# A change to a kernel

A Trainium2 kernel in raw Bass. Each change is traced through the code before it is run; then its result is given, and at the end why.

## The inputs

From the reference program:

~~~python
kernel_name = 'mk_vit_tower_d1_tok_img256_r4_2e78d6'
~~~

The reference program's inputs, by name, type and shape:

~~~text
x: float32 [4, 64, 64, 64]
L0_tok_qkv_w: float32 [192, 64]
L0_tok_qkv_b: float32 [192]
L0_tok_proj_w: float32 [64, 64]
L0_tok_proj_b: float32 [64]
L0_attn_norm_w: float32 [64]
L0_attn_in_proj_w: float32 [256, 64]
L0_attn_conv_w: float32 [128, 1, 4]
L0_attn_conv_b: float32 [128]
L0_attn_A_log: float32 [128, 16]
L0_attn_projB_w: float32 [16, 128]
L0_attn_projC_w: float32 [16, 128]
L0_attn_projDelta_w: float32 [128, 128]
L0_attn_projDelta_b: float32 [128]
L0_attn_D: float32 [128]
L0_attn_out_proj_w: float32 [64, 128]
L0_ffn_router_w1: float32 [64, 32]
L0_ffn_router_b1: float32 [32]
L0_ffn_router_w2: float32 [32, 6]
L0_ffn_router_b2: float32 [6]
L0_ffn_expert_w1: float32 [6, 64, 64]
L0_ffn_expert_b1: float32 [6, 64]
L0_ffn_expert_w2: float32 [6, 64, 64]
L0_ffn_expert_b2: float32 [6, 64]
L0_ffn_expert_w3: float32 [6, 64, 64]
L0_ffn_expert_b3: float32 [6, 64]
~~~

## The kernel

This version passes the check below. Parts that the changes do not touch are left out, as marked.

~~~python
from contextlib import ExitStack
import numpy as np
import concourse.bass as bass
from concourse import mybir
F32 = mybir.dt.float32
F32R = mybir.dt.float32r
ALU = mybir.AluOpType
ACT = mybir.ActivationFunctionType
X_AXIS = mybir.AxisListType.X
B, IMG, C = 4, 64, 64
HEADS, HD, WIN = 8, 8, 8
L = IMG * IMG
CH = 1024
NCH = B * L // CH
PER_IMAGE = L // CH
BAND = 512
NW = IMG // WIN
# ... lines 18 to 20 left out
E, EP, RH = 6, 3, 32
LN_EPS = 1e-5
RMS_EPS = 1.1920929e-07
SCALE = HD ** -0.5
KEPT = [("ident", 128), ("wq", 128), ("wq2", 128), ("wk", 128), ("wk2", 128), ("wv", 128), ("bias_qk", 4),
        ("cos", 64), ("sin", 64), ("wp", 128), ("conv_b", 1), ("delta_b", 1),
# ... lines 27 to 36 stand in the diff
    for name, n in plan:
        out[name] = (at, at + n)
        at += n
    return out, at
# ... lines 41 to 46 stand in the diff
A_USES += [(f"T{_w}", 1) for _w in range(NW)] + [("oT", 0), ("proj", 1)]
# ... lines 48 to 57 stand in the diff
class Signal:
    def __init__(self, sem, per):
        self.sem, self.per = sem, per
    def at(self, chunk, k):
        value = chunk * self.per + k
        return max(value, 0) if isinstance(value, int) else value
class Use:
    def __init__(self, bank, filled, drained, index):
        self.bank, self.index = bank, index
        self.fills, self.drains = filled, drained
        self.filled, self.drained = filled.sem, drained.sem
    def opens(self, chunk):
        return self.drains.at(chunk, self.index)
    def full(self, chunk):
        return self.fills.at(chunk, self.index + 1)
    def empty(self, chunk):
        return self.drains.at(chunk, self.index + 1)
def tower(nc, x, packed, select, out):
    with ExitStack() as ctx:
        def sb(name, shape, dt=F32):
            return ctx.enter_context(nc.sbuf_tensor(name, shape, dt))
        def sem(name):
            return ctx.enter_context(nc.semaphore(name))
        def sig(name, per):
            return Signal(sem(name), per)
        psum = [ctx.enter_context(nc.psum_tensor(f"bank{i}", [128, 512], F32)) for i in range(8)]
        decay_ps, b_ps, y_ps = psum[0:2], psum[2], psum[3]
        def bank_uses(stage, uses, first):
            count = [sum(b == bank for _, b in uses) for bank in range(max(b for _, b in uses) + 1)]
            signals = [(Signal(sem(f"{stage}_filled{b}"), n), Signal(sem(f"{stage}_drained{b}"), n))
                       for b, n in enumerate(count)]
            return {name: Use(psum[first + b], *signals[b], [n for n, x in uses if x == b].index(name))
                    for name, b in uses}
# ... lines 91 to 101 stand in the diff
        a_neg = sb("a_neg", [128, NU])
        h_bias = sb("h_bias", [128, C])
        rw2_2 = sb("rw2_2", [2 * RH, 2 * E])
        rb1_2 = sb("rb1_2", [2 * RH, 1])
        xin = sb("xin", [128, 8, C])
        xT = sb("xT", [128, NW * 64])
        rot = sb("rot", [128, 4, 512])
        q_diag = sb("q_diag", [128, NW, 128])
# ... lines 110 to 115 stand in the diff
        att = sb("att", [128, NW, C])
        attT = xT
        hid = sb("hid", [128, NW, C])
        cen = sb("cen", [128, NW, C])
        sq = sb("sq", [128, NW, C])
# ... lines 121 to 131 left out
        hc = sb("hc", [128, 8, BAND])
        state = sb("state", [128, NU])
        y_gated = sb("y_gated", [128, NW, 2, 64])
        h1 = sb("h1", [128, NW, C])
        fcen = sb("fcen", [128, NW, C])
        fsq = sb("fsq", [128, NW, C])
        fn = fsq
        st_f = sb("st_f", [128, 20, NW])
        rt = sb("rt", [128, 14, NW, E])
# ... lines 141 to 154 stand in the diff
            lo2, hi2 = lo + a, hi if b is None else lo + b
            if lo >= N_KEPT:
                return once[:, lo2 - N_KEPT:hi2 - N_KEPT]
            return wts[:, lo2:hi2]
        def rows(name, n, a=0, b=None):
            return col(name, a, b)[0:n]
        loaded, staged, placed = sem("loaded"), sem("staged"), sem("placed")
# ... lines 162 to 167 stand in the diff
        ln1_dve = sig("ln1_dve", 16)
        ln1_act = sig("ln1_act", 5)
        ln1_pool = sig("ln1_pool", 4)
        tail_kept = sig("tail_kept", 1)
# ... lines 172 to 189 left out
        route_dve = sig("route_dve", 25)
# ... lines 191 to 193 left out
        def past(k):
            return not isinstance(k, int) or k >= 0
# ... lines 196 to 198 left out
        def has(k):
            return not isinstance(k, int) or 0 <= k < NCH
# ... lines 201 to 215 left out
        def _(sp):
# ... lines 217 to 234 left out
            def heads(k, first, last):
                if first == 0:
                    sp.wait_ge(roped.sem, roped.at(k, 1))
                for i in range(first, last):
                    half, h = i // HEADS, i % HEADS
# ... lines 240 to 242 left out
            def queries(k):
                sp.wait_ge(roped.sem, roped.at(k, 2))
# ... lines 245 to 248 left out
            def keep(k, which):
                dram, src, done = ((delta_dram, delta, 3), (xdel_dram, xdel, 4))[which]
                sp.wait_ge(soft_pool.sem, soft_pool.at(k, done))
                sp.dma_start(dram[bass.ts(k, DI), :], src[:, :]).then_inc(kept.sem, 16)
            def store(k, first, last):
                if first == 0:
                    sp.wait_ge(F["out"].drained, F["out"].empty(k))
                for i in range(first, last):
                    par, r = i // WIN, i % WIN
                    dst = out[bass.ts(k * 2 + par, WIN), :, :].rearrange("i (w j) h -> i j w h", w=NW)
                    sp.dma_start(dst[r], res[8 * i:8 * i + 8, :, :]).then_inc(stored.sem, 16)
            def body(c, odd):
                for n in range(SLOTS):
                    far = ahead(c, n, 5)
                    if far:
                        spread_delta(*far)
# ... lines 265 to 272 stand in the diff
                        if 16 <= n < 21:
                            heads(c + 3, 3 * (n - 16), 16 if n == 20 else 3 * (n - 15))
                        if n == 21:
                            queries(c + 3)
                    if has(c + 1):
                        if n == 20:
                            keep(c + 1, 0)
                        if n == 22:
                            keep(c + 1, 1)
# ... lines 282 to 299 stand in the diff
        def _(pe):
            ident = col("ident")
            def turn(to, src, unit, waits):
# ... lines 303 to 305 left out
            def spread_b(k, q, h):
# ... lines 307 to 310 left out
                pe.matmul(b_ps[:, :], col("wb"), xz[:, q, h, :], start=True, stop=True).then_inc(b_full.sem, 1)
            def collect(k, q, quad):
# ... lines 313 to 317 left out
                for g in range(4):
                    n = 4 * quad + g
                    pe.wait_ge(weighted.sem, weighted.at(k, n + 1))
                    last = pe.matmul(y_ps[32 * g:32 * g + 32, :], col("y_sel", 32 * i, 32 * i + 32), hc[:, n % 8, :],
                                     start=False, stop=True, skip_group_check=True)
                last.then_inc(y_quads.sem, 1)
            def fill(use, k):
                if use.index or past(k - 1):
                    pe.wait_ge(use.drained, use.opens(k))
            def attend(k, s):
                if s == 0:
# ... lines 329 to 331 left out
                    for i in range(8):
                        half, at = i // 4, 128 * (i % 4)
# ... lines 334 to 342 left out
                for v in range(2):
                    if s == 5 + v:
                        use = A[f"v{v}"]
                        fill(use, k)
                        for i in range(4):
                            w = 4 * v + i
                            for half in range(2):
                                last = pe.matmul(use.bank[64 * half:64 * half + 64, 128 * i:128 * i + 128],
# ... lines 351 to 358 left out
                if s == 30:
# ... lines 360 to 362 left out
                    for i in range(4):
                        last = pe.transpose(use.bank[:, 128 * i:128 * i + 128], att[:, 2 * i:2 * i + 2, :], ident)
                    last.then_inc(use.filled, 1)
                if s == 31:
                    use = A["proj"]
                    fill(use, k)
                    pe.wait_ge(A["oT"].drained, A["oT"].empty(k))
                    for i in range(4):
                        last = pe.matmul(use.bank[:, 128 * i:128 * i + 128], attT[:, 128 * i:128 * i + 128], col("wp"),
                                         start=True, stop=True)
                    last.then_inc(use.filled, 1)
# ... lines 374 to 378 left out
                pe.matmul(use.bank[:, :], q_diag[:, w, :], k_heads[:, w, :, :], start=True, stop=True)\
                  .then_inc(use.filled, 1)
# ... lines 381 to 395 stand in the diff
                    pe.wait_ge(A["v1"].drained, A["v1"].empty(k))
                    pe.wait_ge(A["v0"].drained, A["v0"].empty(k))
                pe.wait_ge(A[f"T{w}"].drained, A[f"T{w}"].empty(k))
                use = A[f"P{w}"]
                fill(use, k)
                for hp in range(4):
                    for par in range(2):
                        last = pe.matmul(use.bank[64 * par:64 * par + 64, 18 * hp:18 * hp + 18],
                                         probsT[:, w % 2, 128 * hp + 64 * par:128 * hp + 64 * par + 64],
                                         v_diag[:, w, 4 * par + hp, :], start=True, stop=True)
                last.then_inc(use.filled, 1)
            def prepare(k, q, n):
                for s, i2 in ((4, 0), (5, 1)):
                    if n == s:
# ... lines 410 to 412 left out
                        for i in range(4):
                            last = turn(use.bank[0:64, 128 * i:128 * i + 128], xn[:, 4 * i2 + i, :], ident, i == 0)
                        last.then_inc(use.filled, 1)
                for h in range(2):
# ... lines 417 to 424 left out
                    if n == 8 + h:
                        use = Bk[f"z{h}"]
                        fill(use, k)
                        pe.matmul(use.bank[:, :], z_w[:, :], xnT[:, 2 + at:2 + at + BAND], start=True, stop=True)\
                          .then_inc(use.filled, 1)
# ... lines 430 to 436 stand in the diff
                fill(use, k)
                pe.matmul(use.bank[:, :], col(wt), xz[:, q, h, :], start=True, stop=True).then_inc(use.filled, 1)
            def second(k, q, n):
                if n == 2:
                    if past(k - 2):
# ... lines 442 to 448 stand in the diff
                    for w in range(NW):
                        last = pe.matmul(use.bank[:, C * w:C * w + C], y_gated[:, w, :, :], col("w_out"),
                                         start=True, stop=True)
                    last.then_inc(use.filled, 1)
                if n == 12:
                    use = F["fT"]
                    fill(use, k)
                    pe.wait_ge(ln2_pool.sem, ln2_pool.at(k, 2))
                    for i in range(4):
                        last = pe.transpose(use.bank[:, 128 * i:128 * i + 128], fn[:, 2 * i:2 * i + 2, :], ident)
                    last.then_inc(use.filled, 1)
                if n == 13:
# ... lines 461 to 467 stand in the diff
                    for i in range(4):
# ... lines 469 to 571 stand in the diff
        def _(act):
            def tables(name):
                act.preload_act_table_set(name)
            def copy(out_, in_):
                return act.activation(out_, in_, ACT.Copy)
# ... lines 577 to 583 left out
            def values_out(k, s):
                if s in AT["P"]:
                    w = AT["P"].index(s)
                    use = A[f"P{w}"]
                    act.wait_ge(use.filled, use.full(k))
                    if w == 0 and past(k - 1):
                        act.wait_ge(att_ready.sem, att_ready.at(k - 1, 1))
                    copy(pv[:, w, :, :], use.bank[:, 0:72].rearrange("p (h c) -> p h c", h=HEADS)).then_inc(use.drained, 1)
            def attend(k, s):
                if s == 0:
                    use = A["xT"]
                    act.wait_ge(use.filled, use.full(k))
                    copy(xT[:, :].rearrange("p (w i j) -> p w i j", w=NW, i=WIN),
                         use.bank[:, :].rearrange("p (i w j) -> p w i j", w=NW, i=WIN)).then_inc(use.drained, 1)
                for v in range(2):
                    if s == 5 + v:
                        use = A[f"v{v}"]
                        act.wait_ge(use.filled, use.full(k))
                        for half in range(2):
                            p = slice(64 * half, 64 * half + 64)
                            last = copy(v_diag[p, 4 * v:4 * v + 4, :, 9 * half:9 * half + 8],
# ... lines 605 to 628 left out
            def prepare(k, q, n):
                for s, i2 in ((4, 0), (5, 1)):
                    if n == s:
# ... lines 632 to 635 left out
                        for par in range(2):
                            for half in range(2):
                                at = 2 + half + BAND * par
                                dst = xnT[64 * half:64 * half + 64, at:at + BAND].rearrange(
                                    "p (i w j) -> p w i j", i=8, w=8)[:, 4 * i2:4 * i2 + 4, :, :]
                                src = use.bank[0:64, :].rearrange("p (w a i j) -> p w a i j", w=4, a=2, i=8)[:, :, par, :, :]
                                last = copy(dst, src)
                        last.then_inc(use.drained, 1)
                for h in range(2):
# ... lines 645 to 651 left out
                    if n == 8 + h:
                        use = Bk[f"z{h}"]
                        act.wait_ge(use.filled, use.full(k))
                        copy(xz[:, q, 2 + h, :], use.bank[:, :]).then_inc(use.drained, 1)
                if n == 10:
                    tables("silu_and_others")
                    act.wait_ge(Bk["z1"].drained, Bk["z1"].empty(k))
                    act.activation(xz[:, q, :, :], xz[:, q, :, :], ACT.Silu).then_inc(silu_ready.sem, 1)
                    tables("natural_log_exp_and_others")
                for h in range(2):
                    if n == 11 + h:
                        use = Bk[f"d{h}"]
                        at = slice(BAND * h, BAND * h + BAND)
                        act.wait_ge(use.filled, use.full(k))
# ... lines 666 to 668 left out
                        act.activation(delta[:, at], use.bank[:, :], ACT.Relu, bias=col("delta_b"))
                        act.activation(ex_d[:, at], use.bank[:, :], ACT.Abs, bias=col("delta_b")).then_inc(use.drained, 1)
                if n == 13:
                    act.wait_ge(Bk["d1"].drained, Bk["d1"].empty(k))
# ... lines 673 to 679 stand in the diff
                    rep(k, "c1", 1)
            def rep(k, name, h):
                use = Bk[name]
                act.wait_ge(use.filled, use.full(k))
                if past(k - 1):
                    act.wait_ge(weighted.sem, weighted.at(k - 1, NU * h + NU))
                copy(c_rep[:, BAND * h:BAND * h + BAND], use.bank[:, :]).then_inc(use.drained, 1)
            def experts(k, n):
                if n == 6:
                    act.wait_ge(ln2_pool.sem, ln2_pool.at(k, 1))
                    act.activation(fsq[:, :, :], fcen[:, :, :], ACT.Square).then_inc(ln2_act.sem, 1)
                if n == 9:
                    inv_root(k, st_f, ln2_dve, (4, 3), ln2_act, (2, 4))
                if n == 12:
                    use = F["fT"]
                    act.wait_ge(use.filled, use.full(k))
                    copy(fT[:, :], use.bank[:, :]).then_inc(use.drained, 1)
                if n == 13:
# ... lines 698 to 704 stand in the diff
                if n == 18:
                    act.wait_ge(route_dve.sem, route_dve.at(k, 14))
                    act.activation(st_f[:, 14, :], st_f[:, 13, :], ACT.Exp).then_inc(route_act.sem, 1)
                if 24 <= n < 24 + 2 * EP:
                    i = n - 24
                    use = W[f"wb_{PAIRED[i]}"]
                    act.wait_ge(use.filled, use.full(k))
# ... lines 712 to 734 stand in the diff
                    if has(k):
                        values_out(k, s)
                    far = ahead(c, n, 2)
                    if far:
# ... lines 739 to 765 stand in the diff
            def refine(k, st, done, at, v, r0, dst, tmp):
                dve.tensor_tensor(st[:, tmp, :], st[:, r0, :], st[:, r0, :], ALU.mult).then_inc(done.sem, 1)
# ... lines 768 to 773 left out
                dve.tensor_tensor(st[:, dst, :], st[:, tmp, :], st[:, r0, :], ALU.mult).then_inc(done.sem, 1)
# ... lines 775 to 860 left out
                    dve.tensor_scalar(xnT[:, 0:3], xnT[:, CH:CH + 3], col("keep")[:, bass.ds(k, 1)], None, ALU.mult)\
# ... lines 862 to 867 left out
            def experts(k, q, n):
                st, done = st_f, ln2_dve
                if n == 5:
                    use = F["mo"]
                    dve.wait_ge(use.filled, use.full(k))
                    dve.wait_ge(ln1_pool.sem, ln1_pool.at(k, 4))
                    dve.tensor_tensor(h1[:, :, :], use.bank[:, :].rearrange("p (w h) -> p w h", w=NW), h_ln[:, q, :, :], ALU.add)\
                       .then_inc(use.drained, 1)
                    dve.wait_ge(F["mo"].drained, F["mo"].empty(k))
                    dve.tensor_reduce(st[:, 0, :], h1[:, :, :], X_AXIS, ALU.add).then_inc(done.sem, 1)
                    dve.wait_ge(done.sem, done.at(k, 1))
                    dve.tensor_scalar(st[:, 1, :], st[:, 0, :], 1.0 / C, None, ALU.mult).then_inc(done.sem, 1)
                if n == 8:
                    dve.wait_ge(ln2_act.sem, ln2_act.at(k, 1))
                    dve.tensor_reduce(st[:, 2, :], fsq[:, :, :], X_AXIS, ALU.add).then_inc(done.sem, 1)
                    dve.wait_ge(done.sem, done.at(k, 3))
                    dve.tensor_scalar(st[:, 3, :], st[:, 2, :], 1.0 / C, LN_EPS, ALU.mult, ALU.add).then_inc(done.sem, 1)
                if n == 10:
                    dve.wait_ge(ln2_act.sem, ln2_act.at(k, 3))
# ... lines 887 to 893 stand in the diff
                        dve.wait_ge(stored.sem, stored.at(k - 1, 256))
                    dve.tensor_tensor(res[:, :, :], use.bank[:, :].rearrange("p (w h) -> p w h", w=NW), h1[:, :, :],
                                      ALU.add).then_inc(use.drained, 1)
            def route(k, n):
# ... lines 898 to 903 left out
                if n == 15:
                    use = F["lg"]
                    dve.wait_ge(use.filled, use.full(k))
                    dve.tensor_tensor(rt[:, 0, :, :], use.bank[:, 0:NW * E].rearrange("p (w e) -> p w e", w=NW), rb2, ALU.add)\
                       .then_inc(use.drained, 1)
                    dve.wait_ge(F["lg"].drained, F["lg"].empty(k))
# ... lines 910 to 949 left out
                if n == 19:
# ... lines 951 to 960 left out
                    dve.tensor_copy(w_parts[:, :, 0, :], rt[:, 13, :, :]).then_inc(done.sem, 1)
# ... lines 962 to 964 left out
            def body(c, odd):
                for n in range(SLOTS):
# ... lines 967 to 974 left out
                            feed(*near)
                    if has(c - 1) and n == 2:
# ... lines 977 to 984 stand in the diff
                        attend(k, s)
                    if has(c + 2):
                        normalize(c + 2, n)
# ... lines 988 to 1011 stand in the diff
            def center(k, src, mean, dst, done):
                pool.tensor_tensor(dst[:, :, :], src[:, :, :], mean.unsqueeze(2).to_broadcast([128, NW, C]),
                                   ALU.subtract).then_inc(done.sem, 1)
            def scale(k, src, r, dst, done):
                pool.tensor_tensor(dst[:, :, :], src[:, :, :], r.unsqueeze(2).to_broadcast([128, NW, C]),
                                   ALU.mult).then_inc(done.sem, 1)
            def weigh(k, n):
                h, g = n // NU, group(n)
                pool.wait_ge(scanned.sem, scanned.at(k, n + 1))
                if n % NU == 0:
                    pool.wait_ge(Bk[f"c{h}"].drained, Bk[f"c{h}"].empty(k))
# ... lines 1023 to 1028 left out
                else:
                    pool.tensor_tensor(state[:, g:g + 1], hs[:, n % 4, BAND - 1:BAND],
                                       col("keep")[:, bass.ds(k + 1, 1)], ALU.mult).then_inc(stated.sem, 1)
# ... lines 1032 to 1073 left out
            def experts(k, n):
                if n == 5:
                    pool.wait_ge(ln2_dve.sem, ln2_dve.at(k, 2))
                    center(k, h1, st_f[:, 1, :], fcen, ln2_pool)
                if n == 11:
                    pool.wait_ge(ln2_dve.sem, ln2_dve.at(k, 8))
                    pool.wait_ge(ln2_pool.sem, ln2_pool.at(k, 1))
                    scale(k, fcen, st_f[:, 6, :], fn, ln2_pool)
                if 25 <= n < 25 + 2 * EP:
                    i = n - 25
                    j = PAIRED[i]
                    pool.wait_ge(W[f"wb_{j}"].drained, W[f"wb_{j}"].empty(k))
                    pool.tensor_tensor(ew[:, j, :], ew[:, j, :], wb[:, i % 2, :], ALU.mult).then_inc(weighed.sem, 1)
            def body(c, odd):
                for n in range(SLOTS):
# ... lines 1089 to 1091 left out
                    if has(c - 1):
                        experts(c - 1, n)
                    if has(k):
                        attend(k, s)
                    if has(c + 2):
# ... lines 1097 to 1113 stand in the diff
    s = np.zeros((128, N_SELECT), np.float32)
    def put(name, a, row=0, at=0):
        lo = COL[name][0] + at
        w[row:row + a.shape[0], lo:lo + a.shape[1]] = a
# ... lines 1118 to 1121 left out
    parts = [qkv[0:C], qkv[0:C][swap], qkv[C:2 * C], qkv[C:2 * C][swap]]
    biases = [qb[0:C], qb[0:C][swap], qb[C:2 * C], qb[C:2 * C][swap]]
    for half in range(2):
        at = 64 * half
# ... lines 1126 to 1146 left out
    for half in range(2):
# ... lines 1148 to 1184 left out
        for part in range(2):
# ... lines 1186 to 1195 left out
    packed, select = pack(v)
# ... lines 1197 to 1203 left out
~~~

## The check

Each version is built for the chip and then run in the instruction-level simulator with its race detector on. The run must end, and the outputs must be finite and agree with the reference within bounds. A version can fail by a data race, a semaphore race, a deadlock, NaN or inf, wrong values, a read of memory that it has not written, or a refusal by the build. The simulator fills memory that was never written with NaN and refuses most reads of bytes that still belong to an earlier tile.

## Change 1, to the kernel above

~~~diff
--- before.py
+++ after.py
@@ -27,10 +27,11 @@
         ("wdelta", 128), ("wb", 128), ("wc", 128), ("y_sel", 128),
         ("w_out", 64), ("rw1", 2 * RH), ("rb2", E), ("rev", E),
         ("ew1", 2 * EP * 128), ("eb1", EP), ("ew2", EP * 128), ("eb2", EP), ("ew3", EP * C),
-        ("eb3", NW * C), ("keep", NCH + 1)]
+        ("keep", NCH + 1)]
 ONCE = [("bv_rep", 128), ("wp_row", 64), ("normw", 1), ("conv_in", 128), ("conv_tap", 256), ("z_in", 128),
         ("d_skip", 1), ("a_log", NU), ("rb1", 1), ("rw2", E), ("headmask", 8)]
-PACKED = KEPT + ONCE
+APART = [("eb3", NW * C)]
+PACKED = KEPT + ONCE + APART
 SELECT = [("unit_sel", 8 * 128), ("w_sel", EP * 128)]
 def columns(plan):
     at, out = 0, {}
@@ -41,6 +42,7 @@
 COL, N_PACKED = columns(PACKED)
 SEL, N_SELECT = columns(SELECT)
 N_KEPT = sum(n for _, n in KEPT)
+N_ONCE = sum(n for _, n in ONCE)
 A_USES = [("xT", 0), ("k", 1), ("k2", 0), ("q", 1), ("q2", 0), ("v0", 0), ("v1", 1), ("S0", 0), ("S1", 0)]
 for _w in range(NW):
     A_USES += [(f"P{_w}", 0)] + ([(f"S{_w + 2}", 0)] if _w + 2 < NW else [])
@@ -48,10 +50,13 @@
 B_USES = [(n, 0) for n in ("n0", "n1", "conv0", "conv1", "z0", "z1", "d0", "d1", "c0", "c1")]
 PAIRED = (0, 3, 1, 4, 2, 5)
 W_USES = [(f"wb_{_j}", 0) for _j in PAIRED]
-EXPERTS_AT = {(16, False): "h2_0", (16, True): "h1_3", (17, False): "h2_3", (18, False): "h1_1", (19, False): "h2_1",
-              (20, False): "h1_4", (21, False): "h2_4", (21, True): "wT_0", (22, False): "h1_2", (22, True): "wT_1",
-              (23, False): "h2_2", (24, False): "h1_5", (25, False): "h2_5"}
-F_USES = [(n, 0) for n in ("mo", "fT", "r", "h1_0", "lg", *EXPERTS_AT.values(), "outT", "out")]
+G_USES = [(f"{_n}_{_e}", 0) for _e in range(EP) for _n in ("h1", "h2")]
+F_USES = [(n, 0) for n in ("mo", "fT", "r", "h1_0", "lg", "h2_0", "h1_1", "h2_1", "h1_2", "h2_2", "wT", "outT", "out")]
+LAYERS_PE = {(13, True): "h1_0", (16, False): "h2_0", (17, False): "h1_1", (18, True): "h2_1", (19, True): "h1_2",
+             (20, True): "h2_2"}
+LAYERS_ACT = {(14, False): ("h1_0", 0), (14, True): ("h1_0", 1), (16, True): ("h2_0", 0), (17, False): ("h2_0", 1),
+              (17, True): ("h1_1", 0), (18, False): ("h1_1", 1), (19, False): ("h2_1", 0), (19, True): ("h2_1", 1),
+              (20, False): ("h1_2", 0), (20, True): ("h1_2", 1), (21, False): ("h2_2", 0), (21, True): ("h2_2", 1)}
 SLOTS = 2 * NU
 AT = {"S": [9 + 2 * _w for _w in range(NW)], "max": [11 + 2 * _w for _w in range(NW)],
       "T": [12 + 2 * _w for _w in range(NW)], "P": [13 + 2 * _w for _w in range(NW)]}
@@ -91,11 +96,13 @@
         A = bank_uses("a", A_USES, 4)
         Bk = bank_uses("b", B_USES, 6)
         W = bank_uses("w", W_USES, 6)
+        G = bank_uses("g", G_USES, 6)
         F = bank_uses("f", F_USES, 7)
         delta_dram = nc.dram_tensor("delta_rows", (NCH * DI, CH), F32).ap()
         xdel_dram = nc.dram_tensor("xdel_rows", (NCH * DI, CH), F32).ap()
         wts = sb("wts", [128, N_KEPT])
-        w_sel = sb("w_sel", [2 * E, EP, 128], F32R)
+        w_sel = sb("w_sel", [4 * E, 2 * EP, 128], F32R)
+        ident_r = sb("ident_r", [128, 128], F32R)
         conv_w = sb("conv_w", [128, 2, 128])
         z_w = sb("z_w", [128, 128])
         d_diag = sb("d_diag", [128, 128])
@@ -110,6 +117,7 @@
         k_heads = sb("k_heads", [128, NW, HEADS, 64])
         v_diag = sb("v_diag", [128, NW, 8, 18])
         neg_max = sb("neg_max", [128, 2, HEADS])
+        shift = sb("shift", [128, 2, HEADS, 64], F32R)
         probsT = sb("probsT", [128, 2, 512])
         pv = sb("pv", [128, NW, HEADS, HD + 1])
         rec = sb("rec", [128, NW, HEADS])
@@ -141,14 +149,16 @@
         w_parts = sb("w_parts", [128, NW, 2, E], F32R)
         fT = sb("fT", [128, 512])
         rh = sb("rh", [2 * RH, 512])
-        wT = sb("wT", [2 * E, 2, 512], F32R)
-        eb3_2 = sb("eb3_2", [2 * E, C])
+        wT = sb("wT", [4 * E, 512], F32R)
+        eb3_2 = sb("eb3_2", [4 * E, 2, C])
+        ew3_x = sb("ew3_x", [128, EP * C])
+        eb2_x = sb("eb2_x", [128, EP])
         outT = sb("outT", [128, 512])
         e1 = sb("e1", [128, 2, 512])
         wb = e1
         ew = sb("ew", [128, 2 * EP, 512])
         res = sb("res", [128, NW, C])
-        staging = hc[:, 0, :]
+        staging = hc[:, 0:2, :].rearrange("p a b -> p (a b)")
         once = hc[:, 3:5, :].rearrange("p a b -> p (a b)")
         def col(name, a=0, b=None):
             lo, hi = COL[name]
@@ -162,6 +172,7 @@
         setup_pe, setup_act, setup_dve, setup_pool = sem("setup_pe"), sem("setup_act"), sem("setup_dve"), sem("setup_pool")
         x_in = sig("x_in", 16)
         roped = sig("roped", 2)
+        shift_ready = sig("shift_ready", NW)
         heads_in = sig("heads_in", 18 * 16)
         rec_ready = sig("rec_ready", 1)
         att_ready = sig("att_ready", 1)
@@ -265,8 +276,8 @@
                     far = ahead(c, n, 6)
                     if far:
                         spread_xdel(*far)
-                    if has(c - 2) and 2 <= n < 6:
-                        store(c - 2, 4 * (n - 2), 4 * (n - 1))
+                    if has(c - 2) and 4 <= n < 8:
+                        store(c - 2, 4 * (n - 4), 4 * (n - 3))
                     if has(c + 3):
                         if n == 8:
                             load(c + 3)
@@ -282,18 +293,32 @@
             lo, hi = COL["rw2"]
             bias = COL["rb1"][0]
             sp.dma_start(wts[:, :], packed[:, 0:N_KEPT]).then_inc(loaded, 16)
-            sp.dma_start(once[:, 0:N_PACKED - N_KEPT], packed[:, N_KEPT:N_PACKED]).then_inc(loaded, 16)
+            sp.dma_start(once[:, 0:N_ONCE], packed[:, N_KEPT:N_KEPT + N_ONCE]).then_inc(loaded, 16)
             at = SEL["w_sel"][0]
-            sp.dma_start(staging[0:2 * E, 0:EP * 128], select[0:2 * E, at:at + EP * 128]).then_inc(staged, 16)
+            src = select[0:2 * E, at:at + EP * 128]
+            sp.wait_ge(setup_pool, 1)
+            sp.dma_start(staging[0:2 * E, 0:EP * 128], src).then_inc(staged, 16)
+            dst = staging[2 * E:4 * E, EP * 128:2 * EP * 128].rearrange("p (e h c) -> p e h c", e=EP, h=2)
+            src = src.rearrange("p (e h c) -> p e h c", e=EP, h=2)
+            for half in range(2):
+                sp.dma_start(dst[:, :, half, :], src[:, :, 1 - half, :]).then_inc(staged, 16)
             for half in range(2):
                 p = slice(RH * half, RH * half + RH)
                 sp.dma_start(rb1_2[p, :], packed[0:RH, bias:bias + 1], allow_slow_non_contiguous=True).then_inc(placed, 16)
-            sp.wait_ge(setup_dve, 1)
+            sp.wait_ge(setup_dve, 2)
             for half in range(2):
                 p = slice(RH * half, RH * half + RH)
                 sp.dma_start(rw2_2[p, E * half:E * half + E], packed[0:RH, lo:hi]).then_inc(placed, 16)
                 b3 = COL["eb3"][0]
-                sp.dma_start(eb3_2[E * half:E * half + E, :], packed[0:E, b3:b3 + C]).then_inc(placed, 16)
+                for part in range(2):
+                    at = E * (2 * half + part)
+                    sp.dma_start(eb3_2[at:at + E, half, :], packed[0:E, b3:b3 + C]).then_inc(placed, 16)
+                p, other = slice(64 * half, 64 * half + 64), slice(64 - 64 * half, 128 - 64 * half)
+                lo, hi = COL["ew3"]
+                sp.dma_start(ew3_x[p, :], packed[other, lo:hi]).then_inc(placed, 16)
+                lo, hi = COL["eb2"]
+                sp.dma_start(eb2_x[p, :], packed[other, lo:hi], allow_slow_non_contiguous=True).then_inc(placed, 16)
+                lo, hi = COL["rw2"]
             run(sp, body)
             sp.wait_ge(stored.sem, stored.at(NCH - 1, 256))
         @block.tensor
@@ -381,15 +406,12 @@
             def turned(k, w):
                 use = A[f"T{w}"]
                 fill(use, k)
-                pe.wait_ge(A[f"S{w}"].drained, A[f"S{w}"].empty(k))
+                pe.wait_ge(shift_ready.sem, shift_ready.at(k, w + 1))
                 for hp in range(4):
                     at = slice(128 * hp, 128 * hp + 128)
                     pe.matmul(use.bank[:, at], k_heads[:, w, 2 * hp:2 * hp + 2, :], q_diag[:, w, :], start=True, stop=True)
-                    for half in range(2):
-                        h = 2 * hp + half
-                        last = pe.matmul(use.bank[64 * half:64 * half + 64, at],
-                                         neg_max[:, w % 2, h:h + 1].to_broadcast([128, 64]), ident,
-                                         start=False, stop=True, skip_group_check=True)
+                    last = pe.matmul(use.bank[:, at], shift[:, w % 2, 2 * hp:2 * hp + 2, :], ident_r[:, :],
+                                     start=False, stop=True, skip_group_check=True)
                 last.then_inc(use.filled, 1)
             def values(k, w):
                 if w == 0:
@@ -430,7 +452,9 @@
                     if n == 11 + h:
                         pe.wait_ge(silu_ready.sem, silu_ready.at(k, 1))
                         from_x(k, q, f"d{h}", "wdelta", h)
-                if n == 19:
+                if n == 22:
+                    if past(k - 2):
+                        pe.wait_ge(G["h2_2"].drained, G["h2_2"].empty(k - 2))
                     from_x(k, q, "c0", "wc", 0)
             def from_x(k, q, name, wt, h):
                 use = Bk[name]
@@ -442,7 +466,7 @@
                         pe.wait_ge(W["wb_5"].drained, W["wb_5"].empty(k - 2))
                     from_x(k, q, "c1", "wc", 1)
             def experts(k, n):
-                if n == 3:
+                if n == 4:
                     use = F["mo"]
                     fill(use, k)
                     pe.wait_ge(gated.sem, gated.at(k, 2))
@@ -461,7 +485,6 @@
                     use = F["r"]
                     fill(use, k)
                     pe.matmul(use.bank[0:2 * RH, :], col("rw1"), fT[:, :], start=True, stop=True).then_inc(use.filled, 1)
-                    layer1(k, 0)
                 if n == 14:
                     use = F["lg"]
                     fill(use, k)
@@ -469,103 +492,111 @@
                         last = pe.matmul(use.bank[:, 2 * E * i:2 * E * i + 2 * E], rh[:, 128 * i:128 * i + 128],
                                          rw2_2[:, :], start=True, stop=True)
                     last.then_inc(use.filled, 1)
-                if n == 26:
+                if n == 22:
+                    use = F["wT"]
+                    fill(use, k)
+                    pe.wait_ge(route_dve.sem, route_dve.at(k, 25))
+                    for i in range(4):
+                        last = pe.transpose(use.bank[0:4 * E, 128 * i:128 * i + 128],
+                                            w_parts[:, 2 * i:2 * i + 2, :, :].bitcast(F32), ident)
+                    last.then_inc(use.filled, 1)
+                if n == 25:
                     use = F["outT"]
                     fill(use, k)
                     for s in range(2):
-                        pe.matmul(use.bank[64 * s:64 * s + 64, :], eb3_2[:, :], wT[:, s, :].bitcast(F32),
+                        pe.matmul(use.bank[64 * s:64 * s + 64, :], eb3_2[:, s, :], wT[:, :].bitcast(F32),
                                   start=True, stop=True)
-                for e, slot in enumerate((26, 28, 30)):
+                for e, slot in enumerate((27, 29, 31)):
                     if n == slot:
                         layer3(k, e)
-                if n == SLOTS:
+                if n == SLOTS + 1:
                     use = F["out"]
                     fill(use, k)
                     for i in range(4):
                         last = pe.transpose(use.bank[:, 128 * i:128 * i + 128], outT[:, 128 * i:128 * i + 128], ident)
                     last.then_inc(use.filled, 1)
-            def layer(k, name):
-                what, j = name.split("_")
-                j = int(j)
-                if what == "h1":
-                    layer1(k, j)
-                if what == "h2":
-                    layer2(k, j)
-                if what == "wT":
-                    parts(k, j)
-            def parts(k, s):
-                use = F[f"wT_{s}"]
-                fill(use, k)
-                if s == 0:
-                    pe.wait_ge(route_dve.sem, route_dve.at(k, 25))
-                for i in range(4):
-                    last = pe.transpose(use.bank[0:2 * E, 128 * i:128 * i + 128],
-                                        w_parts[:, 2 * i + s, :, :].bitcast(F32), ident)
-                last.then_inc(use.filled, 1)
-            def weights(k, n, last_b):
+            def weights(k, n, before, chunk):
                 if 23 <= n < 23 + 2 * EP:
                     j = PAIRED[n - 23]
                     use = W[f"wb_{j}"]
                     fill(use, k)
-                    if n == 23 and last_b:
-                        name, chunk = last_b
-                        pe.wait_ge(Bk[name].drained, Bk[name].empty(chunk))
-                    pe.matmul(use.bank[:, :], w_sel[:, j % EP, :], wT[:, j // EP, :], start=True, stop=True)\
+                    if n == 23:
+                        pe.wait_ge(before.drained, before.empty(chunk))
+                        pe.wait_ge(F["wT"].drained, F["wT"].empty(k))
+                    pe.matmul(use.bank[:, :], w_sel[:, j, :], wT[:, :], start=True, stop=True)\
                       .then_inc(use.filled, 1)
-            def layer1(k, j):
-                use = F[f"h1_{j}"]
-                fill(use, k)
-                at = 128 * j
-                pe.matmul(use.bank[:, :], col("ew1", at, at + 128), fT[:, :], start=True, stop=True)\
-                  .then_inc(use.filled, 1)
-            def layer2(k, j):
-                use = F[f"h2_{j}"]
-                fill(use, k)
-                at = 128 * (j % EP)
-                pe.matmul(use.bank[:, :], col("ew2", at, at + 128), e1[:, PAIRED.index(j) % 2, :], start=True, stop=True)\
-                  .then_inc(use.filled, 1)
+            def layers(k, n, late, before):
+                name = LAYERS_PE.get((n, late))
+                if name:
+                    what, e = name.split("_")
+                    if what == "h1":
+                        layer1(k, int(e), before)
+                    else:
+                        layer2(k, int(e))
+            def layer1(k, e, before):
+                uses = F[f"h1_{e}"], G[f"h1_{e}"]
+                for use in uses:
+                    fill(use, k)
+                if e == 0 and before:
+                    pe.wait_ge(before[0].drained, before[0].empty(before[1]))
+                for s, use in enumerate(uses):
+                    p, at = slice(64 * s, 64 * s + 64), 128 * (EP * s + e)
+                    pe.matmul(use.bank[:, :], col("ew1", at, at + 128)[p], fT[p, :], start=True, stop=True)\
+                      .then_inc(use.filled, 1)
+            def layer2(k, e):
+                uses = F[f"h2_{e}"], G[f"h2_{e}"]
+                for use in uses:
+                    fill(use, k)
+                pe.matmul(uses[0].bank[:, 0:8], col("ew2", 128 * e, 128 * e + 128), e1[:, 0, 0:8], start=True, stop=True)
+                for s, use in enumerate(uses):
+                    for par in range(2):
+                        p, to, at = slice(64 * par, 64 * par + 64), 64 * (par ^ s), 128 * e + 64 * par
+                        last = pe.matmul(use.bank[to:to + 64, :], col("ew2", at, at + 64)[p], e1[p, s, :],
+                                         start=True, stop=True)
+                    last.then_inc(use.filled, 1)
             def layer3(k, e):
                 use = F["outT"]
                 pe.wait_ge(weighed.sem, weighed.at(k, 2 * e + 2))
                 for s in range(2):
-                    last = pe.matmul(use.bank[64 * s:64 * s + 64, :], col("ew3", C * e, C * e + C), ew[:, EP * s + e, :],
+                    w3 = ew3_x[:, C * e:C * e + C] if s else col("ew3", C * e, C * e + C)
+                    last = pe.matmul(use.bank[64 * s:64 * s + 64, :], w3, ew[:, EP * s + e, :],
                                      start=False, stop=True, skip_group_check=True)
                 if e == EP - 1:
                     last.then_inc(use.filled, 1)
             def body(c, odd):
-                last_b = ("c0", c + 1) if has(c + 1) else ("c1", c) if has(c) else None
+                before_layers = ((Bk["d1"], c + 1) if has(c + 1) else (Bk["c1"], c) if has(c) else
+                                 (W["wb_5"], c - 2) if has(c - 2) else None)
+                before_weights = (Bk["c0"], c + 1) if has(c + 1) else (G["h2_2"], c - 1)
                 for n in range(SLOTS):
                     k, s = attention_at(c, n)
                     if has(c) and n == 14:
                         spread_b(c, odd, 1)
                     if has(c + 1) and n == 30:
                         spread_b(c + 1, 1 - odd, 0)
-                    if has(c - 2) and n == 0:
-                        experts(c - 2, SLOTS)
+                    if has(c - 2):
+                        experts(c - 2, SLOTS + n)
                     if has(c - 1) and n == 1:
                         collect(c - 1, 1 - odd, 7)
                     if has(c) and n % 4 == 1 and n >= 5:
                         collect(c, odd, (n - 5) // 4)
                     if has(c):
                         second(c, odd, n)
-                    if has(c - 1) and (n, False) in EXPERTS_AT:
-                        layer(c - 1, EXPERTS_AT[n, False])
                     if has(c - 1):
+                        layers(c - 1, n, False, before_layers)
                         experts(c - 1, n)
                     if has(c + 1):
                         prepare(c + 1, 1 - odd, n)
                     if has(k):
                         attend(k, s)
-                    if has(c - 1) and (n, True) in EXPERTS_AT:
-                        layer(c - 1, EXPERTS_AT[n, True])
                     if has(c - 1):
-                        weights(c - 1, n, last_b)
+                        layers(c - 1, n, True, before_layers)
+                        weights(c - 1, n, *before_weights)
             pe.wait_ge(loaded, 32)
             pe.matmul(y_ps[:, 0:C], rows("bv_rep", 65), rows("wp_row", 65), start=True, stop=True)\
               .then_inc(setup_pe, 1)
-            pe.wait_ge(placed, 96)
-            pe.wait_ge(setup_dve, 9)
-            pe.wait_ge(setup_pool, 6)
+            pe.wait_ge(placed, 192)
+            pe.wait_ge(setup_dve, 11)
+            pe.wait_ge(setup_pool, 7)
             pe.wait_ge(setup_act, 2)
             run(pe, body)
         @block.scalar
@@ -673,7 +704,7 @@
                     act.activation(ex_d[:, :], ex_d[:, :], ACT.Exp, scale=-1.0).then_inc(soft_act.sem, 1)
                     act.wait_ge(soft_act.sem, soft_act.at(k, 1))
                     act.activation(ln_d[:, :], ex_d[:, :], ACT.Ln, bias=1.0).then_inc(soft_act.sem, 1)
-                if n == 20:
+                if n == 22:
                     rep(k, "c0", 0)
             def second(k, n):
                 if n == 2:
@@ -698,7 +729,6 @@
                     use = F["r"]
                     act.wait_ge(use.filled, use.full(k))
                     act.activation(rh[:, :], use.bank[0:2 * RH, :], ACT.Relu, bias=rb1_2[:, :]).then_inc(use.drained, 1)
-                    layer(k, "h1_0")
                 if n == 15:
                     act.wait_ge(route_dve.sem, route_dve.at(k, 3))
                     act.activation(rt[:, 2, :, :], rt[:, 1, :, :], ACT.Exp).then_inc(route_act.sem, 1)
@@ -712,23 +742,32 @@
                     if i > 1 or past(k - 1):
                         act.wait_ge(weighed.sem, weighed.at(k, i - 1))
                     copy(wb[:, i % 2, :], use.bank[:, :]).then_inc(use.drained, 1)
-                if n == 31:
+                if n == 22:
+                    use = F["wT"]
+                    act.wait_ge(use.filled, use.full(k))
+                    copy(wT[:, :], use.bank[0:4 * E, :]).then_inc(use.drained, 1)
+                if n == SLOTS:
                     use = F["outT"]
                     act.wait_ge(use.filled, use.full(k))
                     copy(outT[:, :], use.bank[:, :]).then_inc(use.drained, 1)
-            def layer(k, name):
-                what, j = name.split("_")
-                j = int(j)
-                use, e = F[name], j % EP
-                act.wait_ge(use.filled, use.full(k))
-                if what == "h1":
-                    act.activation(e1[:, PAIRED.index(j) % 2, :], use.bank[:, :], ACT.Relu, bias=col("eb1", e, e + 1))\
-                       .then_inc(use.drained, 1)
-                if what == "h2":
-                    act.activation(ew[:, j, :], use.bank[:, :], ACT.Relu, bias=col("eb2", e, e + 1))\
-                       .then_inc(use.drained, 1)
-                if what == "wT":
-                    copy(wT[:, j, :], use.bank[0:2 * E, :]).then_inc(use.drained, 1)
+            def layers(k, n, late):
+                if (n, late) in LAYERS_ACT:
+                    name, s = LAYERS_ACT[n, late]
+                    what, e = name.split("_")
+                    e = int(e)
+                    use = (F, G)[s][name]
+                    act.wait_ge(use.filled, use.full(k))
+                    if what == "h1":
+                        act.activation(e1[:, s, :], use.bank[:, :], ACT.Relu, bias=col("eb1", e, e + 1)).then_inc(use.drained, 1)
+                    else:
+                        bias = eb2_x[:, e:e + 1] if s else col("eb2", e, e + 1)
+                        act.activation(ew[:, EP * s + e, :], use.bank[:, :], ACT.Relu, bias=bias).then_inc(use.drained, 1)
+            def shift_out(k, s):
+                if s in AT["max"]:
+                    w = AT["max"].index(s)
+                    act.wait_ge(A[f"S{w}"].drained, A[f"S{w}"].empty(k))
+                    copy(shift[:, w % 2, :, :], neg_max[:, w % 2, :].unsqueeze(2).to_broadcast([128, HEADS, 64]))\
+                        .then_inc(shift_ready.sem, 1)
             def body(c, odd):
                 for n in range(SLOTS):
                     k, s = attention_at(c, n)
@@ -739,27 +778,30 @@
                         decay(*far)
                     if has(c):
                         second(c, n)
-                    if has(c - 1) and (n, False) in EXPERTS_AT:
-                        layer(c - 1, EXPERTS_AT[n, False])
+                    if has(k):
+                        shift_out(k, s)
                     if has(c - 1):
+                        layers(c - 1, n, False)
                         experts(c - 1, n)
+                    if has(c - 2):
+                        experts(c - 2, SLOTS + n)
                     if has(c + 1):
                         prepare(c + 1, 1 - odd, n)
                     if has(k):
                         attend(k, s)
                     if has(c + 2):
                         normalize(c + 2, n)
-                    if has(c - 1) and (n, True) in EXPERTS_AT:
-                        layer(c - 1, EXPERTS_AT[n, True])
+                    if has(c - 1):
+                        layers(c - 1, n, True)
             act.wait_ge(loaded, 32)
             act.activation(a_neg[:, :], col("a_log"), ACT.Exp).then_inc(setup_act, 1)
             act.wait_ge(setup_act, 1)
             act.activation(a_neg[:, :], a_neg[:, :], ACT.Copy, scale=-1.0).then_inc(setup_act, 1)
             act.wait_ge(setup_act, 2)
             tables("natural_log_exp_and_others")
-            act.wait_ge(placed, 96)
-            act.wait_ge(setup_pool, 6)
-            act.wait_ge(setup_dve, 9)
+            act.wait_ge(placed, 192)
+            act.wait_ge(setup_pool, 7)
+            act.wait_ge(setup_dve, 11)
             run(act, body)
         @block.vector
         def _(dve):
@@ -887,7 +929,7 @@
                     refine(k, st_f, ln2_dve, 4, 3, 5, 6, 7)
                 if 15 <= n < 20:
                     route(k, n)
-                if n == SLOTS + 1:
+                if n == SLOTS + 3:
                     use = F["out"]
                     dve.wait_ge(use.filled, use.full(k))
                     if past(k - 1):
@@ -977,8 +1019,8 @@
                         gated_out(c - 1, 1 - odd, 1)
                     if has(c) and n == 19:
                         gated_out(c, odd, 0)
-                    if has(c - 2) and n == 1:
-                        experts(c - 2, odd, SLOTS + 1)
+                    if has(c - 2):
+                        experts(c - 2, odd, SLOTS + n)
                     if has(c + 1):
                         prepare(c + 1, n)
                     if has(k):
@@ -988,24 +1030,26 @@
                     if has(c - 1):
                         experts(c - 1, 1 - odd, n)
             dve.memset(rw2_2[:, :], 0.0).then_inc(setup_dve, 1)
+            dve.memset(eb3_2[:, :, :], 0.0).then_inc(setup_dve, 1)
             dve.memset(xnT[:, :], 0.0).then_inc(setup_dve, 1)
             dve.wait_ge(loaded, 32)
-            dve.wait_ge(staged, 16)
-            dve.tensor_copy(w_sel[:, :, :], staging[0:2 * E, 0:EP * 128].rearrange("p (a b) -> p a b", a=EP))\
+            dve.wait_ge(staged, 48)
+            dve.tensor_copy(w_sel[:, :, :], staging[0:4 * E, 0:2 * EP * 128].rearrange("p (a b) -> p a b", a=2 * EP))\
                .then_inc(setup_dve, 1)
+            dve.tensor_copy(ident_r[:, :], col("ident")).then_inc(setup_dve, 1)
             dve.tensor_scalar(d_diag[:, :], col("ident"), col("d_skip"), None, ALU.mult).then_inc(setup_dve, 1)
             dve.tensor_scalar(conv_w[:, 0, :], col("conv_in"), col("normw"), None, ALU.mult).then_inc(setup_dve, 1)
             dve.tensor_scalar(z_w[:, :], col("z_in"), col("normw"), None, ALU.mult).then_inc(setup_dve, 1)
-            dve.wait_ge(setup_dve, 5)
+            dve.wait_ge(setup_dve, 7)
             dve.tensor_tensor(conv_w[:, 1, :], conv_w[:, 0, :], col("conv_tap", 128, 256), ALU.mult)\
                .then_inc(setup_dve, 1)
-            dve.wait_ge(setup_dve, 7)
+            dve.wait_ge(setup_dve, 9)
             dve.tensor_tensor(conv_w[:, 0, :], conv_w[:, 0, :], col("conv_tap", 0, 128), ALU.mult)\
                .then_inc(setup_dve, 1)
             dve.wait_ge(setup_pe, 1)
             dve.tensor_copy(h_bias[:, :], y_ps[:, 0:C]).then_inc(setup_dve, 1)
-            dve.wait_ge(setup_dve, 9)
-            dve.wait_ge(setup_pool, 6)
+            dve.wait_ge(setup_dve, 11)
+            dve.wait_ge(setup_pool, 7)
             run(dve, body)
         @block.gpsimd
         def _(pool):
@@ -1097,17 +1141,18 @@
                         normalize(c + 2, n)
                     if has(c + 1):
                         prepare(c + 1, 1 - odd, n)
+            pool.memset(staging[0:4 * E, :], 0.0).then_inc(setup_pool, 1)
             pool.memset(q_diag[:, :, :], 0.0).then_inc(setup_pool, 1)
             pool.memset(v_diag[:, :, :, :], 0.0).then_inc(setup_pool, 1)
             pool.memset(k_heads[:, :, :, :], 0.0).then_inc(setup_pool, 1)
             for half in range(2):
-                pool.wait_ge(setup_pool, 2 + half)
+                pool.wait_ge(setup_pool, 3 + half)
                 pool.memset(v_diag[64 * half:64 * half + 64, :, :, 9 * half + 8:9 * half + 9], 1.0)\
                     .then_inc(setup_pool, 1)
-            pool.wait_ge(setup_pool, 5)
+            pool.wait_ge(setup_pool, 6)
             pool.memset(state[:, :], 0.0).then_inc(setup_pool, 1)
-            pool.wait_ge(setup_pool, 6)
-            pool.wait_ge(setup_dve, 9)
+            pool.wait_ge(setup_pool, 7)
+            pool.wait_ge(setup_dve, 11)
             run(pool, body)
 def pack(v):
     w = np.zeros((128, N_PACKED), np.float32)
~~~

### Trace

1. Hunks in order.
- KEPT loses `eb3` (512 columns); new APART holds it after ONCE; `N_ONCE` added.
- G_USES added; F_USES is now 13 names; the layer timetables are replaced.
- G is placed on bank 6 (with B and W); `w_sel` is 24×6×128, `ident_r` is new.
- `shift` [128,2,8,64] F32R is new; `wT` becomes [24,512]; `eb3_2` becomes [24,2,64]; `ew3_x`, `eb2_x` are new; `staging` is two hc slots.
- `shift_ready`, 8 per chunk.
- SP: store moves to n 4..7; setup DMAs are rewritten.
- PE: `turned` uses `shift`; c0 goes from 19 to 22; mo from 3 to 4; wT, outT, layers and weights are rewritten; setup waits become 192/11/7.
- ACT: c0 at 22, wT at 22, outT at SLOTS, new `layers`, `shift_out`.
- DVE: out at SLOTS+3; setup counts. Pool: staging memset; setup counts.

2. Setup counts. DVE: rw2_2 1, eb3_2 2, xnT 3, w_sel 4, ident_r 5, d_diag 6, conv_w0 7, z_w 8, conv_w1 9, conv_w0 10, h_bias 11. `wait_ge(setup_dve, 7)` covers the first conv_w0, 9 covers its reader conv_w1, and SP's 2 covers both zeroed tables. Pool: staging 1, q 2, v 3, k 4, ones 5 and 6, state 7; the wait of 3 covers the v_diag zeroing. `placed`: 2 + 2×(1+2+1+1) = 12 DMAs = 192. `staged`: 3 DMAs = 48. All agree.

3. Does the staging data overlap `once`? Staging is hc 0:2 (1024 columns, 768 used); `once` is hc 3:5. N_ONCE = 128+64+1+128+256+128+1+16+1+6+8 = 737, under 1024. Pool zeroes rows 0..23 first, since SP has `wait_ge(setup_pool, 1)`. DVE reads all 24 rows after 48. `eb3` is read only from `packed` in DRAM, so its out-of-range `once` offset is unused in the printed lines.

4. Routing weights. The transpose of `w_parts[:, 2i:2i+2]` gives 2×2×6 = 24 rows ordered (window parity, part, expert). `w_sel` rows 0..11 fill columns j=0..2 and rows 12..23 fill j=3..5 with the 64-column halves swapped. `eb3_2` puts parity `half` at rows 6(2·half+part), column block `half`. Both index spaces match `w_sel[:, j, :]` and `eb3_2[:, s, :]`; zeros elsewhere come from the two memsets.

5. Does the swap stay consistent? layer2: s=0 puts block par at 64·par; s=1 puts par 0 at 64 and par 1 at 0. The s=1 bias is `eb2_x`, loaded from `packed[other]`, and layer 3 uses `ew3_x`, likewise swapped; the s=1 `w_sel` halves are swapped too. Layer 1 takes column 128(3s+e) and rows 64s.., which is expert index j=3s+e as before. Dropping the other rows relies on zero blocks in `pack`, whose lines are left out. The separate `e1` halves and block shapes fit that reading.

6. Are the row tiles safe in PSUM? Layer 1 tiles write banks 7 and 6. Layer 2's two row tiles write different quadrants of one bank in each pass. The Trainium skill (PSUM) reports a collision for row tiles in one bank × quadrant, and different quadrants run clean. The small full-width matmul to columns 0:8 is overwritten by later `start=True` writes; its e1 input was waited on through `fill` of both h2 uses, which follow both h1 drains.

7. Bank 6 chain in body c: c1(c) at 2, n0..d1(c+1) at 4..12, G(c-1) at 13..20, c0(c+1) at 22, W(c-1) at 23..28. Links: n0 opens after c1 through B's index 0; h1_0 waits `before` = d1(c+1); c0 waits `G["h2_2"]` for k-2 = c-1; n==23 waits c0(c+1); c1 next waits wb_5(k-2). First trip c=1: c0 of chunk 2 waits G chunk 0, and past(0) holds. Last trips: c=15 uses c1(15) and then G h2_2(14); c=16 uses wb_5(14) and then G h2_2(15). No bank 6 gap.

8. Bank 7 chain: mo, fT, r, h1_0, lg, h2_0, h1_1, h2_1, h1_2, h2_2, wT, outT, out. PE meets them at 4, 12, 13, 13 late, 14, 16, 17, 18 late, 19 late, 20 late, 22, 25..31, then 1 of the next body. The order matches F_USES, and each fill waits for the previous drain, so mixed DVE/ACT increments cannot substitute for one another.

9. Can ACT and PE stall on each other? h1_0 needs r drained at ACT 13; ACT drains h1_0 at 14 early, which frees PE's lg at 14. h2_0 at 16 needs lg from DVE 15 and G h1_0 from ACT 14 late. h1_1 at 17 needs G h2_0 from ACT 17 early, then ACT 17 late and 18 early serve h2_1 at 18 late. h1_2 at 19 late needs G h2_1 at ACT 19 late; PE has already issued its attention work of slot 19. h2_2 at 20 late needs ACT 20 late; wT at 22 needs ACT 21 late. In c+2's terms outT is copied at n=0, transposed at 1, added by DVE at 3, and mo fills at 4. No cycle appears.

10. `shift` hazards. ACT writes `shift[w%2]` after S{w} drained; PE T{w} waits `shift_ready.at(k, w+1)`. Could ACT overwrite what T{w-2} still reads? PE issues T{w-2} at slot 8+2w and S{w} at 9+2w; the skill's TensorE page says matmuls start and complete in program order, so S{w} filled, then DVE's drain, then ACT follow T{w-2}. DVE rewriting neg_max at w is behind S{w} filled, which is behind T{w-2}, which waited for ACT's copy of w-2. Both close.

11. Is the shift product right? lhsT is [128, 2×64] and the moving side is the identity, giving neg_max[query, head] for each of 64 keys per half, added on the whole [128,128] block. Both operands are F32R, written as F32R by ACT and DVE. Any rounding changes all keys of one query alike and cancels in the normalisation column of `v_diag`.

12. Reuse of SBUF. e1 as `wb` at 24: PE's wb follows h2_2. e1 at the next h1_0: PE passed `weighed` 6 in layer 3 first. ew, wT, fT and outT rewrites each wait on a PE fill issued after their last PE reader. DVE reads h1 for `out` at n=3; before writing it at n=5 it waits for `F["mo"].filled`, and PE's fill of mo waits for the drain of `out`. `res` waits `stored`.

13. Space: shift +4096, ident_r +512, eb3_2 +256, ew3_x +768, eb2_x +12, w_sel +1536, wT −2048, wts −2048, a net of about +3.1 KB per partition. Left-out allocations prevent a total. References to the former wT names in left-out lines cannot be seen either.

14. No fault was found. The riskiest new access is G on bank 6 between B and W; it is closed by `pe.wait_ge(before[0].drained, before[0].empty(before[1]))` and the c0 wait on `G["h2_2"]`. The residual risks are space and a row-tiling rule of the build. The forecast is that it passes.

Verdict before the run: it passes the check (chance of passing: 78 in 100).

### Result

The version passed the check. It also gave the right result on a Trainium2 chip.

## Why change 1 passed

A near version failed with a data race:

~~~text
RaceCondition: Single-core race (core 0)
WRITE(wT) without proper synchronization with prior op READ(wT) which is PE instruction #4488, but this WRITE is only synchronized with PE instructions through #4487.
Prior Instruction I-5939 :  PE Matmult wait:S[g_drained0]>=90 out=[dt.float32@bank6_set:[[512, 128], [1, 512]]] in=[dt.float32r@wT_set:[[512, 24], [1, 512]], dt.float32r@w_sel_set:[[768, 24], [1, 128]]] start_tensor_calc=True stop_tensor_calc=True tile_size=(32, 128) tile_position=(0, 0)  update:S[w_filled0]++1
[cut]
~~~

From that version to this one:

~~~diff
--- before.py
+++ after.py
@@ -523,4 +523,5 @@
                     if n == 23:
                         pe.wait_ge(before.drained, before.empty(chunk))
+                        pe.wait_ge(F["wT"].drained, F["wT"].empty(k))
                     pe.matmul(use.bank[:, :], w_sel[:, j, :], wT[:, :], start=True, stop=True)\
                       .then_inc(use.filled, 1)
~~~

The place that broke in the near version is the first routing-weight matmul at n==23. It reads `wT`, which ACT writes at n==22 with `copy(wT[:, :], use.bank[0:4 * E, :])`. `pe.wait_ge(F["wT"].drained, F["wT"].empty(k))` orders that read after the copy. It is the only line that differs from the near version.

For c = 1 to 14, `before_weights` is c0 of chunk c+1. ACT issues the `wT` copy in `experts(c - 1, n)` before `rep(k, "c0", 0)` in `prepare`, both at n==22. The Trainium skill gives ScalarE a strict FIFO queue, so c0's drain comes behind the copy.

With NCH = 16, c = 15 has no c0 ahead and falls back to `(G["h2_2"], c - 1)`. G has 6 uses per chunk, so chunk 14 waits for 14·6 + 6 = 90, which is the message's `g_drained0>=90`. ACT makes that drain at (21, True), before the copy.

In the near version the matmul could therefore read old `wT`. The unordered write is likely chunk 14's copy: it waits only for the transpose, likely #4487, while the reader is #4488. By the same code c = 16 (value 96) is exposed too; the printed message shows only the value 90. The message faults a write that is not ordered with a prior read; in these last trips the bank 6 wait on G's `h2_2` does not order the two.

The trace in hindsight. The forecast was right, but the deciding wait was missed. Step 7 reached the exact spot, "c=15 uses c1(15) and then G h2_2(14)", and checked it for bank 6 only. Step 12 covers `wT` rewrites after old readers, not the new read after its write. Step 14 names the bank 6 waits, and no step cites the wait on `F["wT"].drained`.

Step 9 is false in "wT at 22 needs ACT 21 late": `F["wT"]` follows F's `h2_2`, drained at (21, False); the late one is G's, which c0 waits for. No cycle follows from either.

Step 6 overreaches in "different quadrants run clean": the page it cites measured that for pairs of different engines, and the vendor guide quoted there says that different row tiles cannot access one bank at the same time.

Step 5 rested on the left-out zero blocks of `pack`, and step 13 on unseen allocations. The pass settles the space and the build's acceptance of the row tiles; the right chip result supports the block layout and row tiling there.

To carry over. When a wait on one PSUM bank's drain falls back to another use in the last trips, check whether it still implies the SBUF write that the matmul reads; if not, a wait on that write's own drain orders the two.
